# A change to a kernel

A Trainium2 kernel in raw Bass. Each change is traced through the code before it is run; then its result is given, and at the end why.

## The inputs

From the reference program:

~~~python
kernel_name = 'mk_gnn_preln_d4_gnn_r8_c2b613'
~~~

The reference program's inputs, by name, type and shape:

~~~text
x: float32 [1250, 512]
src: int32 [20000]
dst: int32 [20000]
edge_type_2: int32 [20000]
edge_weight: float32 [20000]
node_vec: float32 [1250]
L0_gnn_basis1: float32 [30, 512, 512]
L0_gnn_att1: float32 [2, 30]
L0_gnn_gate_w1: float32 [2, 512, 1]
L0_gnn_root1: float32 [512, 512]
L0_gnn_bias1: float32 [512]
L0_gnn_basis2: float32 [30, 512, 512]
L0_gnn_att2: float32 [2, 30]
L0_gnn_gate_w2: float32 [2, 512, 1]
L0_gnn_root2: float32 [512, 512]
L0_gnn_bias2: float32 [512]
L1_gnn_W0_1: float32 [512, 512]
L1_gnn_W1_1: float32 [512, 512]
L1_gnn_b1: float32 [512]
L1_gnn_W0_2: float32 [512, 512]
L1_gnn_W1_2: float32 [512, 512]
L1_gnn_b2: float32 [512]
L2_gnn_Ws_self: float32 [3, 512, 512]
L2_gnn_Ws_neigh: float32 [3, 512, 512]
L2_gnn_bs: float32 [3, 512]
L3_gnn_W: float32 [4, 512, 128]
L3_gnn_a: float32 [4, 256]
~~~

## The kernel

This version passes the check below. Parts that the changes do not touch are left out, as marked.

~~~python
from contextlib import ExitStack
import numpy as np
import concourse.bass as bass
from concourse import mybir
# ... lines 5 to 10 stand in the diff
NODES, H, EDGES, HEADS, LAT = 1250, 512, 20000, 4, 128
P = 125
NT = NODES // P
KT = H // 128
EC = EDGES // P
BUCKETS = NT * NT
CAP = 256
SLOTS = BUCKETS * CAP
CHUNKS = SLOTS // 128
BASES = 30
# ... lines 21 to 23 left out
RGCN0, RGCN1, CONV0, CONV1, SAGE0, SAGE1, SAGE2, GAT = range(8)
LAYERS = [RGCN0, RGCN1, CONV0, CONV1, SAGE0, SAGE1, SAGE2]
def is_rgcn(l):
    return l in (RGCN0, RGCN1)
def is_conv(l):
    return l in (CONV0, CONV1)
def is_sage(l):
    return l in (SAGE0, SAGE1, SAGE2)
# ... lines 32 to 35 left out
def build(nc, a, out):
    ctx = ExitStack()
    with ctx:
        def sb(name, shape, dt=F32):
            return ctx.enter_context(nc.sbuf_tensor(name, shape, dt))
        def sem(name):
            return ctx.enter_context(nc.semaphore(name))
        def scratch(name, shape, dt):
            return nc.dram_tensor(name, shape, dt, kind="Internal").ap()
# ... lines 45 to 68 stand in the diff
        stage_c = h_all[:, 5:8, :].rearrange("p a b -> p (a b)")[:, 0:1250].bitcast(BF16).rearrange("p (n k c) -> p n k c", n=2, k=NT)
        wts = sb("wts", [128, 3, KT, H])
        hT = sb("hT", [128, 2, KT, P])
        bias = sb("bias", [128, 2, H])
        work = sb("work", [128, 8, H])
        zt = work[:, 0:2]
# ... lines 75 to 80 stand in the diff
        slot = edges[0:P, 640:800].bitcast(I32)
        table = edges[:, 800:1600].rearrange("p (j f) -> p j f", f=4)
        iota4 = edges[:, 0:256].bitcast(BF16).rearrange("p (c j) -> p c j", j=4)
        node_bf = edges[:, 1600:1800].bitcast(BF16).rearrange("p (v j) -> p v j", v=2)
        coef_bf = edges[:, 1800:2200].bitcast(BF16).rearrange("p (v j) -> p v j", v=4)
# ... lines 86 to 92 left out
        rel_node = edges[0:P, 1760:2080].rearrange("p (v c) -> p v c", v=2)
        tile_base = edges[0:P, 2080:2080 + NT]
        rest_row = work[:, :, :].rearrange("p a b -> p (a b)")[0:P, 1024:1024 + NODES].bitcast(BF16).rearrange("p (v c) -> p v c", v=2)
        ident = sb("ident", [128, 128])
        hT_flat = hT[:, :, :, :].rearrange("p a k c -> p (a k c)")
# ... lines 98 to 103 stand in the diff
        att = sb("att", [128, 2, 2 * BASES])
        gate_w = sb("gate_w", [128, 2, KT, 2])
        gates = sb("gates", [128, 2, 2])
        score_w = sb("score_w", [128, KT, 8])
        node_scale = sb("node_scale", [128, NT])
        inv_deg = sb("inv_deg", [128, NT])
# ... lines 110 to 113 left out
        ps = ctx.enter_context(nc.psum_tensor("ps", [128, 8, 512], F32))
        const_ready = sem("const_ready")
        edge_in = sem("edge_in")
        dve_step = sem("dve_step")
        pool_step = sem("pool_step")
# ... lines 119 to 122 left out
        faults_ready = sem("faults_ready")
# ... lines 124 to 132 left out
        row_stored = sem("row_stored")
        rest_in = sem("rest_in")
        rest_used = sem("rest_used")
        rest_out = sem("rest_out")
        rest_degree = sem("rest_degree")
# ... lines 138 to 143 stand in the diff
        basis2_used = sem("basis2_used")
        sum_moved = sem("sum_moved")
        diag_ready = sem("diag_ready")
# ... lines 147 to 162 left out
        zact_out = sem("zact_out")
        zvec_mm = sem("zvec_mm")
        zvec_out = sem("zvec_out")
        split_done = sem("split_done")
        agg_mm = sem("agg_mm")
# ... lines 168 to 171 left out
        hot_ready = sem("hot_ready")
        hot_used = sem("hot_used")
# ... lines 174 to 181 stand in the diff
        gat_in = sem("gat_in")
        a_in = sem("a_in")
# ... lines 184 to 192 left out
        typed_in = sem("typed_in")
# ... lines 194 to 197 left out
        expd = sem("expd")
        attn = sem("attn")
# ... lines 200 to 206 stand in the diff
        def pair_hot(m):
            def view(flat, floats):
                return flat[:, floats].bitcast(BF16).rearrange("p (v c j) -> p v c j", c=128, j=4)
            if m % 3 < 2:
                hots = view(work_flat, slice(1536 * (m % 3), 1536 * (m % 3 + 1)))
                return [hots[:, v] for v in range(6)], hots[:, 0:2], hots[:, 2:6]
# ... lines 213 to 218 stand in the diff
        first_diag = rk[0:P, 1760:1760 + P]
        same_tile = rk[0:P, 1888:1888 + P]
        later_tile = zr[0:P, 6400:6400 + P]
        drops = zr[0:P, 6528:6528 + EC]
        tails = zr[0:P, 6688:6688 + NT]
        starts = zr[0:P, 6698:6698 + NT]
        faults = zr[0:P, 6708:6708 + 4]
        skipped = zr[:, 6712:6713]
        rank = rk[0:P, 2016:2176]
        high = rk[0:P, 2176:2336]
        first_stats = rk[0:P, 2336:2336 + 6 * NT].rearrange("p (t v) -> p t v", v=6)
        first_mv = rk[0:P, 2396:2396 + 4 * NT].rearrange("p (t v) -> p t v", v=4)
        hh = zr[:, 0:NT * HEADS * (LAT + 1)].rearrange("p (t h f) -> p t h f", t=NT, h=HEADS)
        z0 = NT * HEADS * (LAT + 1)
        ad_rows = zr[:, z0:z0 + 4 * NODES].rearrange("p (h c) -> p h c", h=HEADS)
# ... lines 234 to 240 stand in the diff
        top_rows = wts_flat[0:2 * NT, 4 * NODES:4 * NODES + 2 * P].rearrange("p (n c) -> p n c", n=2)
        score_rows = wts[0:8, 1].rearrange("p k f -> p (k f)")[:, 0:NODES]
        neg_vec = work_flat[0:P, 8 * H - NODES:8 * H]
        max_t = edges[0:P, 0:NODES].rearrange("p (k c) -> p k c", k=NT)
# ... lines 245 to 271 left out
        def agg_before(l):
            return NT * l
# ... lines 274 to 284 left out
        NBAS = 2 * BASES
        EARLY = NBAS
        FIRST_STD = 18
        @block.sync
        def _(sp):
            sp.dma_start(rk[0:P, 0:160].bitcast(I32), a["src"].rearrange("(p c) -> p c", p=P)).then_inc(edge_in, 16)
# ... lines 291 to 293 left out
            def load_basis2(n):
                b, kh = divmod(n, 2)
                buffers = 4 if n < EARLY else 2
                if n >= buffers:
                    sp.wait_ge(basis2_used, n - buffers + 1)
                sp.dma_start(early_ring[:, n % 4] if n < EARLY else basis2_ring[:, n % 2],
# ... lines 300 to 313 stand in the diff
            for n in range(BEFORE_Z, EARLY):
                load_basis2(n)
            sp.wait_ge(scattered, 16 * EC)
            with sp.If(general == 0):
                sp.dma_start(table, table_d.rearrange("(p j) f -> p j f", p=128)).then_inc(table_in, 16)
                for qd in range(NT):
                    sp.wait_ge(pair_act, 5 * (qd + 1))
                    sp.dma_start(weight_d[qd], stage_w[0:P, qd % 2].rearrange("p k c -> p (k c)")).then_inc(stage_out[qd % 2], 16)
                    sp.dma_start(count_d[:, qd, :], stage_c[0:P, qd % 2].rearrange("p k c -> p (k c)")).then_inc(stage_out[qd % 2], 16)
                for n in range(2):
                    sp.wait_ge(stage_out[n], 16 * NT)
            with sp.Else():
# ... lines 326 to 328 left out
                with sp.Fori(0, NT) as qd:
                    sp.wait_ge(pair_typed, 5 * qd + 6)
# ... lines 331 to 354 stand in the diff
                load_basis2(n)
            with sp.If(general != 0):
                load_rests(RGCN1, typed_rest)
            for l in (CONV0, CONV1):
# ... lines 359 to 376 stand in the diff
            for h in range(HEADS):
# ... lines 378 to 402 left out
        def _(pool):
            pool.dma_start(att[:, 0, :], a["L0_gnn_att1"].rearrange("r b -> (r b)").partition_broadcast(128)).then_inc(att_in, 16)
            pool.dma_start(att[:, 1, :], a["L0_gnn_att2"].rearrange("r b -> (r b)").partition_broadcast(128)).then_inc(att_in, 16)
            pool.memset(ident[:, :], 0.0).then_inc(pool_step, 1)
            pool.memset(tri[:, :], 1.0).then_inc(pool_step, 1)
            pool.memset(ones_bf[:, :], 1.0).then_inc(const_ready, 1)
            pool.memset(ones_f, 1.0).then_inc(const_ready, 1)
            pool.memset(eps[:, :], LN_EPS).then_inc(const_ready, 1)
            pool.iota(iota_c[:, :], [[1, 128]], base=0, channel_multiplier=0,
                      allow_small_or_imprecise_dtypes=True).then_inc(const_ready, 1)
# ... lines 413 to 419 stand in the diff
            def load_layer(l):
                if is_rgcn(l):
                    s = str(l + 1)
                    pool.dma_start(wts[:, 2], a["L0_gnn_root" + s].rearrange("(k p) f -> p k f", p=128)).then_inc(weights_in, 16)
# ... lines 424 to 427 left out
                elif is_conv(l):
                    s = str(l - CONV0 + 1)
                    pool.dma_start(wts[:, 0], a["L1_gnn_W1_" + s].rearrange("(k p) f -> p k f", p=128)).then_inc(weights_in, 16)
                    pool.dma_start(wts[:, 2], a["L1_gnn_W0_" + s].rearrange("(k p) f -> p k f", p=128)).then_inc(weights_in, 16)
                    pool.dma_start(bias[:, l % 2], a["L1_gnn_b" + s].partition_broadcast(128)).then_inc(weights_in, 16)
                elif is_sage(l):
                    pool.dma_start(wts[:, 0], a["L2_gnn_Ws_neigh"][l - SAGE0].rearrange("(k p) f -> p k f", p=128)).then_inc(weights_in, 16)
                    pool.dma_start(wts[:, 2], a["L2_gnn_Ws_self"][l - SAGE0].rearrange("(k p) f -> p k f", p=128)).then_inc(weights_in, 16)
                    pool.dma_start(bias[:, l % 2], a["L2_gnn_bs"][l - SAGE0].partition_broadcast(128)).then_inc(weights_in, 16)
# ... lines 437 to 453 left out
            for l in LAYERS:
# ... lines 455 to 461 left out
                if l in (RGCN1, CONV1, SAGE2):
# ... lines 463 to 472 left out
                    for t in range(NT):
# ... lines 474 to 479 left out
                        if t + 2 < NT:
# ... lines 481 to 486 stand in the diff
            pool.wait_ge(agg_mm, agg_before(GAT))
            pool.memset(hh[:, :, :, LAT:LAT + 1], 1.0).then_inc(gat_in, 1)
        @block.tensor
        def _(pe):
            pe.wait_ge(const_ready, 6)
# ... lines 492 to 497 left out
            def sum_faults():
# ... lines 499 to 513 stand in the diff
                if n == 4:
# ... lines 515 to 582 left out
            def aggregate(l):
                if is_rgcn(l) or is_sage(l):
                    pe.wait_ge(split_done, splits_before(l + 1))
                else:
                    pe.wait_ge(zact_out, z_before(l + 1, act_groups))
                if l == SAGE0:
                    pe.wait_ge(deg_out, 1)
                if not is_conv(l):
                    with pe.If(general != 0):
                        rels = 2 if is_rgcn(l) else 1
                        if l:
                            pe.wait_ge(agg_out, agg_before(l))
                        first = rest_before(l) + (NT if l == SAGE0 else 0)
                        for t in range(NT):
                            if rest_tiles_before(l) + t:
                                pe.wait_ge(rest_out, rest_tiles_before(l) + t)
# ... lines 599 to 608 stand in the diff
                    g = NT * l + t
                    if g >= 2:
                        pe.wait_ge(agg_out, g - 1)
                    bank = ps[0:P, 6 + g % 2, :]
                    if is_conv(l):
                        n = (l - CONV0) * NT + t
                        pe.wait_ge(slab_in[n % 4], 16 * (n // 4 + 1))
# ... lines 616 to 630 stand in the diff
            pe.wait_ge(zvec_out, z_before(RGCN1, vec_groups))
# ... lines 632 to 647 left out
            with pe.Else():
                with pe.Fori(0, NT) as qd:
                    with pe.Fori(0, NT // 2) as qp:
                        pe.wait_ge(pair_typed, 5 * qd + qp + 1)
                        for bb in range(2):
                            def chunk(c, first, last_one):
                                pe.wait_ge(chunk_hot, (10 * qd + 2 * qp + bb) * EC + c + 2)
# ... lines 655 to 664 left out
                pe.wait_ge(pair_typed, BUCKETS // 2 + 1)
            aggregate(RGCN0)
# ... lines 667 to 684 stand in the diff
            weight_products(GAT)
            def transpose_tops(h):
                pe.wait_ge(top_ready, h + 1)
                pe.transpose(ps[0:2 * NT, top_bank(h), 256:256 + P], score2[0:P, h].rearrange("p v t -> p (v t)"),
                             ident[0:P, 0:P]).then_inc(top_transposed, 1)
            pe.wait_ge(zact_out, z_before(GAT + 1, act_groups))
# ... lines 691 to 707 left out
        @block.scalar
# ... lines 709 to 734 stand in the diff
                g = NT * l + t
                act.wait_ge(transposed, g + 1)
                if g >= 2 and l != GAT:
                    wait_tiles(act, g - 1)
                act.activation(hT_tile(g).rearrange("p k c -> p (k c)"), ps[:, g % 2, 0:KT * P], ACT.Copy).then_inc(hT_ready, 1)
            def empty_groups(l):
# ... lines 741 to 743 left out
                for t in range(NT):
# ... lines 745 to 747 left out
                    if is_rgcn(l):
                        act.wait_ge(zact_mm, q + 1)
                        act.activation(gates[0:P, t % 2, :], ps[0:P, 2 + q % 2, 0:2], ACT.Sigmoid).then_inc(zact_out, 1)
                        act.wait_ge(zact_out, q + 1)
                        q += 1
                    for r in range(2 if is_rgcn(l) else 1):
                        act.wait_ge(zact_mm, q + 1)
                        bank = ps[0:P, 2 + q % 2, :]
                        if is_conv(l):
                            act.activation(zfull[0:P, t, :], bank, ACT.Copy).then_inc(zact_out, 1)
                        elif l == GAT:
                            act.activation(hh[0:P, t, :, 0:LAT], bank.rearrange("p (h f) -> p h f", h=HEADS), ACT.Copy).then_inc(zact_out, 1)
                        else:
                            scale = gates[0:P, t % 2, r:r + 1] if is_rgcn(l) else 1.0
# ... lines 762 to 768 stand in the diff
            wait_tiles(act, NT)
            act.wait_ge(basis2_used, EARLY)
            act.activation(wts[:, 0:2].rearrange("p r k f -> p (r k f)"), early_sum.rearrange("p r k f -> p (r k f)"), ACT.Copy).then_inc(sum_moved, 1)
            def empty_pair(m):
                qd, qp = divmod(m, NT // 2)
                act.wait_ge(hot_used, m + 1)
                bank = 2 * m % 8
# ... lines 776 to 780 left out
                act.activation(typed(1), blk(1), ACT.Copy, scale=-1.0).then_inc(pair_typed, 1)
                if qp == 0 and qd >= 2:
                    act.wait_ge(stage_out[qd % 2], 32 * (qd // 2))
                act.activation(stage_c[0:P, qd % 2, 2 * qp:2 * qp + 2, :], blk(2), ACT.Copy)
                act.activation(stage_w[0:P, qd % 2, 2 * qp:2 * qp + 2, :], blk(3), ACT.Copy).then_inc(pair_act, 1)
# ... lines 786 to 828 left out
        def _(dve):
            steps = [0]
            def step(ins):
                steps[0] += 1
                ins.then_inc(dve_step, 1)
                dve.wait_ge(dve_step, steps[0])
# ... lines 835 to 846 left out
            qs, qd = quo[:, 0:EC], quo[:, EC:2 * EC]
# ... lines 848 to 859 left out
            dve.scalar_tensor_tensor(same_tile, ps[0:P, 4, 0:P], qd[:, EC - 1:EC], tri[0:P, 0:P], ALU.is_equal, ALU.mult).then_inc(tails_ready, 1)
# ... lines 861 to 864 left out
            dve.memset(faults[:, 3:4], 0.0)
            dve.wait_ge(carry_ready, 1)
            step(dve.tensor_tensor(tile_hot[:, :, 0], ps[0:P, 5, 0:NT], starts, ALU.add))
            step(dve.tensor_tensor_scan(running_row, same_row, hot_row, 0.0, ALU.mult, ALU.add))
# ... lines 869 to 876 stand in the diff
            dve.tensor_tensor(rank, rank, high, ALU.add)
            dve.wait_ge(faults_summed, 1)
            step(dve.tensor_reduce(skipped, ps[:, 4, 256:260], AX.X, ALU.add))
            dve.tensor_scalar(overflow[:, :], skipped, 0.5, None, ALU.is_ge).then_inc(overflow_ready, 1)
            step(dve.tensor_scalar(skipped, skipped, float(SLOTS), None, ALU.mult))
            dve.tensor_scalar(slot, rank, skipped[0:P], None, ALU.add).then_inc(slots_ready, 1)
# ... lines 883 to 889 left out
            def sum_basis2(n, sums):
                b, kh = divmod(n, 2)
# ... lines 892 to 894 left out
                half = early_ring[:, n % 4] if n < EARLY else basis2_ring[:, n % 2]
# ... lines 896 to 923 left out
            def one_more(l):
                if l == RGCN0 and summed[0] < EARLY:
# ... lines 926 to 931 stand in the diff
                for t in range(NT):
# ... lines 933 to 941 stand in the diff
                    dve.wait_ge(zvec_mm, qv + 1)
                    bank = ps[0:P, 4 + qv % 2, :]
                    if is_conv(l):
                        dve.scalar_tensor_tensor(selfs[0:P, t], bank, node_scale[0:P, t:t + 1], bias[0:P, l % 2, :],
                                                 ALU.mult, ALU.add).then_inc(zvec_out, 1)
                    else:
                        dve.tensor_tensor(selfs[0:P, t], bank, bias[0:P, l % 2, :], ALU.add).then_inc(zvec_out, 1)
                    one_more(l)
            def epilogue(l, t):
                g = NT * l + t
                dve.wait_ge(agg_mm, g + 1)
                bank = ps[0:P, 6 + g % 2, :]
# ... lines 954 to 974 left out
            def add_rests(l):
                if is_conv(l):
                    return
                rels = 2 if is_rgcn(l) else 1
# ... lines 979 to 988 left out
            def all_edges():
# ... lines 990 to 1011 left out
                with dve.Fori(0, NT) as qd:
                    with dve.Fori(0, NT // 2) as qp:
# ... lines 1014 to 1019 left out
                        for bb in range(2):
# ... lines 1021 to 1023 left out
                            with dve.Fori(0, EC) as c:
                                wait_marks()
                                dve.wait_ge(chunk_used, (10 * qd + 2 * qp + bb) * EC + c + 1)
                                src, dst = rel_node[:, 0, bass.ds(c, 1)], rel_node[:, 1, bass.ds(c, 1)]
# ... lines 1028 to 1032 left out
                                dve.tensor_scalar(onehots[0:P, 1, 0, :], iota_c[0:P, :], dst, raw_type[:, 0, bass.ds(c, 1)], ALU.is_equal, ALU.mult).then_inc(chunk_hot, 1)
                        dve.wait_ge(chunk_used, (10 * qd + 2 * qp + 2) * EC + 1)
                        def blk(v):
                            return ps[0:P, 0:2, v * P:(v + 1) * P]
                        def cols(ap):
                            return ap[:, bass.ds(qp * (2 * P), 2 * P)].rearrange("p (n c) -> p n c", n=2)
                        total = cols(stage_w[0:P, 1].rearrange("p k c -> p (k c)"))
                        for v in range(3):
                            if v < 2:
                                near = cols(adj[0:P, v, bass.ds(qd, 1), :].rearrange("p o n -> p (o n)"))
# ... lines 1043 to 1049 stand in the diff
                        mark(dve.tensor_copy(total, blk(0)))
                        wait_marks()
                        dve.tensor_tensor(total, total, blk(1), ALU.add)
                        dve.tensor_copy(cols(stage_w[0:P, 0].rearrange("p k c -> p (k c)")), blk(3)).then_inc(pair_typed, 1)
                    dve.wait_ge(row_stored, 96 * qd + 96)
# ... lines 1055 to 1089 left out
            dve.wait_ge(basis2_used, 2 * BASES)
            dve.engine_nop().then_inc(w2_ready, 1)
            def score_weights(n):
                v, kp = divmod(n, 2)
                if n == 0:
                    dve.wait_ge(weights_in, 16 * loads_before(GAT + 1))
# ... lines 1096 to 1100 left out
            for l in LAYERS[1:]:
                self_terms_and_splits(l)
                if l == CONV0:
# ... lines 1104 to 1110 stand in the diff
                        dve.wait_ge(rest_degree, 1)
                    step(dve.tensor_scalar(inv_deg[0:P, :], inv_deg[0:P, :], 1.0, None, ALU.max))
                    dve.reciprocal(inv_deg[0:P, :], inv_deg[0:P, :]).then_inc(deg_out, 1)
                    dve.wait_ge(deg_out, 1)
                add_rests(l)
                for t in range(NT):
# ... lines 1117 to 1125 stand in the diff
            dve.tensor_scalar(minus_dst[0:P], score[0:P, :, 0:4], -1.0, None, ALU.mult)
            dve.tensor_scalar(minus_slope_dst[0:P], score[0:P, :, 0:4], -SLOPE, None, ALU.mult)
            def tile_top(h, t):
                step(dve.tensor_tensor_reduce(max_t, adj[0:P, 0, :, t * P:(t + 1) * P], ad_rows[0:P, h, :].rearrange("p (k c) -> p k c", k=NT),
                                              1.0, NEG, ALU.add, ALU.max, top[0:P, h, t:t + 1]))
            def finish_tops(h):
                src = score[0:P, :, 4 + h]
# ... lines 1133 to 1135 left out
                dve.scalar_tensor_tensor(score2[0:P, h, 1], src, -SLOPE, top[0:P, h], ALU.mult, ALU.add).then_inc(top_ready, 1)
# ... lines 1137 to 1141 left out
            def finish_head(h):
# ... lines 1143 to 1148 left out
                for t in range(NT):
                    c0 = (t % 3) * (LAT + 1)
# ... lines 1151 to 1157 stand in the diff
                if vector_neg(i):
                    dve.tensor_scalar(neg_vec, head_rows[0:P, h % 2, 1, :], minus_slope_dst[0:P, k, h:h + 1], 0.0,
                                      ALU.add, ALU.max).then_inc(neg_ready, 1)
# ... lines 1161 to 1205 left out
~~~

## The check

Each version is built for the chip and then run in the instruction-level simulator with its race detector on. The run must end, and the outputs must be finite and agree with the reference within bounds. A version can fail by a data race, a semaphore race, a deadlock, NaN or inf, wrong values, a read of memory that it has not written, or a refusal by the build. The simulator fills memory that was never written with NaN and refuses most reads of bytes that still belong to an earlier tile.

## Change 1, to the kernel above

~~~diff
--- before.py
+++ after.py
@@ -5,6 +5,7 @@
 F32 = mybir.dt.float32
 BF16 = mybir.dt.bfloat16
 I32 = mybir.dt.int32
+F32R = mybir.dt.float32r
 ALU = mybir.AluOpType
 ACT = mybir.ActivationFunctionType
 AX = mybir.AxisListType
@@ -45,24 +46,28 @@
         table_d = scratch("edge_table", [SLOTS, 4], F32)
         weight_d = scratch("adj_weight", [NT, P, NODES], F32)
         count_d = scratch("adj_count", [P, NT, NODES], BF16)
-        typed_d = scratch("adj_typed", [P, 2, NT, NODES], BF16)
-        count_rest_d = scratch("count_rest", [P, NT, NODES], BF16)
+        sum_d = scratch("adj_sum", [P, NT, NODES], BF16)
+        count_rest_d = scratch("count_rest", [P, NT, NODES], F32)
         typed_rest_d = scratch("typed_rest", [P, 2, NT, NODES], BF16)
         total_d = scratch("count_total", [P, NT, NODES], F32)
         x_d = scratch("x_resid", [3, NODES, H], F32)
         hin_d = scratch("conv_in", [NODES, H], F32)
         rows_d = scratch("gat_rows", [2, 8, NODES], F32)
+        big_at = -(-nc.sbuf_base // 32) * 32
         big = sb("big", [128, 12500 + NT * H])
         adj = big[:, 0:12500].bitcast(BF16).rearrange("p (r k n) -> p r k n", r=2, k=NT)
         selfs = big[:, 12500:].rearrange("p (t f) -> p t f", t=NT)
+        counts = nc.alloc_sbuf_tensor_at("counts", [128, NT, NODES], F32R, offset=big_at)
+        zr_at = -(-nc.sbuf_base // 32) * 32
         zr = sb("zr", [128, 15360])
+        z_parts = nc.alloc_sbuf_tensor_at("z_parts", [128, 2, NT, H], F32R, offset=zr_at)
         parts = zr[:, :].bitcast(BF16).rearrange("p (r s k f) -> p r s k f", r=2, s=3, k=NT)
         zfull = zr[:, 0:NT * H].rearrange("p (k f) -> p k f", k=NT)
         tile_hot = zr[0:P, 0:NT * EC].rearrange("p (k c) -> p k c", k=NT)
         same_dst = zr[0:P, 1600:1600 + NT * EC].rearrange("p (k c) -> p k c", k=NT)
         running = zr[0:P, 3200:3200 + NT * EC].rearrange("p (k c) -> p k c", k=NT)
         chosen = zr[0:P, 4800:4800 + NT * EC].rearrange("p (k c) -> p k c", k=NT)
-        basis_ring = zr[:, 8000:8000 + 4096].rearrange("p (n k f) -> p n k f", n=4, k=2)
+        basis_ring = zr[:, 8000:8000 + 4096].rearrange("p (n c f) -> p n c f", n=4, c=2)
         rk = zr[:, 12096:15360]
         h_all = sb("h_all", [128, NT, H])
         stage_w = h_all[:, 0:5, :].rearrange("p a b -> p (a b)")[:, 0:2500].rearrange("p (n k c) -> p n k c", n=2, k=NT)
@@ -75,6 +80,7 @@
         xin = work[:, 2:4]
         hin = work[:, 4:6]
         ht_tmp = work[:, 6:8]
+        ones_r = sb("ones_r", [128, 2], F32R)
         onehots = work[:, :, :].rearrange("p a b -> p (a b)").bitcast(BF16)[:, 0:2 * 6 * 128].rearrange("p (n v c) -> p n v c", n=2, v=6)
         edges = sb("edges", [128, 2240])
         rec = edges[0:P, 0:640].rearrange("p (c f) -> p c f", f=4)
@@ -98,6 +104,9 @@
         diag = hT_flat[:, 0:512].rearrange("p (n c) -> p n c", n=4)
         tri = hT_flat[:, 512:640]
         ones_f = hT_flat[:, 640:768]
+        ident_pair = hT_flat[:, 768:832]
+        att_pair = hT_flat[:, 832:832 + BASES].rearrange("p (j r) -> p j r", r=2)
+        count_slab = edges[0:P, 0:NODES].rearrange("p (k c) -> p k c", k=NT)
         rest_slab = hT_flat[0:P, 0:625].bitcast(BF16).rearrange("p (k c) -> p k c", k=NT)
         iota_c = sb("iota_c", [128, 128], BF16)
         ones_bf = sb("ones_bf", [128, EC], BF16)
@@ -138,6 +147,7 @@
         total_in = sem("total_in")
         table_in = sem("table_in")
         att_in = sem("att_in")
+        pairs_ready = sem("pairs_ready")
         basis_in = [sem(f"basis_in{n}") for n in range(4)]
         basis_used = sem("basis_used")
         basis2_in = [sem(f"basis2_in{n}") for n in range(4)]
@@ -174,8 +184,10 @@
         pair_act = sem("pair_act")
         pair_typed = sem("pair_typed")
         stage_out = [sem(f"stage_out{n}") for n in range(2)]
-        typed_stored = sem("typed_stored")
-        count_in = sem("count_in")
+        typed_summed = sem("typed_summed")
+        sum_stored = sem("sum_stored")
+        ones_ready = sem("ones_ready")
+        counts_in = sem("counts_in")
         slab_in = [sem(f"slab_in{n}") for n in range(4)]
         deg_mm = sem("deg_mm")
         deg_out = sem("deg_out")
@@ -200,7 +212,6 @@
         attn_used = sem("attn_used")
         head_out = sem("head_out")
         stored = sem("stored")
-        gat_typed = sem("gat_typed")
         work_flat = work[:, :, :].rearrange("p a b -> p (a b)")
         h_flat = h_all[:, :, :].rearrange("p a b -> p (a b)")
         wts_flat = wts[:, :, :, :].rearrange("p r k f -> p (r k f)")
@@ -213,6 +224,7 @@
             nodes = view(h_flat, slice(8 * H, 9 * H))
             coefs = view(work_flat, slice(3072, 4096))
             return [nodes[:, v] for v in range(2)] + [coefs[:, v] for v in range(4)], nodes, coefs
+        stage_rest = h_flat[0:P, 5 * H + NODES // 2:5 * H + NODES // 2 + NODES]
         def slab(n):
             return big[0:P, 5 * NODES + NODES * (n % 4):5 * NODES + NODES * (n % 4 + 1)]
         bucket = rk[0:P, 1600:1760]
@@ -234,7 +246,6 @@
         neg_t = zr[:, z0 + 4 * NODES:z0 + 6 * NODES].rearrange("p (n c) -> p n c", n=2)
         attn_t = zr[:, z0 + 6 * NODES:z0 + 8 * NODES].rearrange("p (n c) -> p n c", n=2)
         hT_gat = zr[:, 10360:10360 + H * NT * P // 128].rearrange("p (t k c) -> p t k c", t=NT, k=KT)
-        type1_in = zr[0:P, 7680:7680 + 5 * NODES].bitcast(BF16).rearrange("p (k n) -> p k n", k=NT)
         pos_t = h_flat[:, 0:3 * NODES].rearrange("p (n c) -> p n c", n=3)
         total_row = h_flat[0:P, 3 * NODES:4 * NODES]
         head_rows = wts_flat[:, 0:4 * NODES].rearrange("p (n v c) -> p n v c", n=2, v=2)
@@ -300,14 +311,16 @@
                              a["L0_gnn_basis2"][b].rearrange("(k p) f -> p k f", p=128)[:, 2 * kh:2 * kh + 2, :]
                              ).then_inc(basis2_in[n % 4], 16)
             for n in range(NBAS):
-                kh, b = divmod(n, BASES)
+                kh, m = divmod(n, BASES)
                 if n == 8:
                     sp.dma_start(h_all[0:P], a["x"].rearrange("(t p) f -> p t f", p=P)).then_inc(first_x_in, 16)
                 if n >= 4:
                     sp.wait_ge(basis_used, n - 3)
-                sp.dma_start(basis_ring[:, n % 4],
-                             a["L0_gnn_basis1"][b].rearrange("(k p) f -> p k f", p=128)[:, 2 * kh:2 * kh + 2, :]
-                             ).then_inc(basis_in[n % 4], 16)
+                c0 = 4 * kh + 2 * (m % 2)
+                for b in range(2):
+                    sp.dma_start(basis_ring[64 * b:64 * b + 64, n % 4],
+                                 a["L0_gnn_basis1"][m - m % 2 + b].rearrange("(c i) f -> i c f", i=64)[:, c0:c0 + 2, :]
+                                 ).then_inc(basis_in[n % 4], 16)
                 if FIRST_BASIS2 <= n < FIRST_BASIS2 + BEFORE_Z:
                     load_basis2(n - FIRST_BASIS2)
             general = overflowed(sp)
@@ -331,24 +344,23 @@
                     sp.dma_start(weight_d[bass.ds(qd, 1)].rearrange("o p n -> p (o n)"), stage_w[0:P, 0].rearrange("p k c -> p (k c)")).then_inc(row_stored, 16)
                     sp.dma_start(total_d[:, bass.ds(qd, 1), :].rearrange("p o n -> p (o n)"), stage_w[0:P, 1].rearrange("p k c -> p (k c)")).then_inc(row_stored, 16)
                     sp.dma_start(count_d[:, bass.ds(qd, 1), :].rearrange("p o n -> p (o n)"), stage_c[0:P, 0].rearrange("p k c -> p (k c)")).then_inc(row_stored, 16)
-                    sp.dma_start(count_rest_d[:, bass.ds(qd, 1), :].rearrange("p o n -> p (o n)"), stage_c[0:P, 1].rearrange("p k c -> p (k c)")).then_inc(row_stored, 16)
+                    sp.dma_start(count_rest_d[:, bass.ds(qd, 1), :].rearrange("p o n -> p (o n)"), stage_rest).then_inc(row_stored, 16)
                     for r in range(2):
                         sp.dma_start(typed_rest_d[:, r, bass.ds(qd, 1), :].rearrange("p o n -> p (o n)"), rest_row[:, r, :]).then_inc(row_stored, 16)
                 sp.wait_ge(row_stored, 96 * NT)
             def load_rests(l, src):
+                to = count_slab if is_sage(l) else rest_slab
                 wait_tiles(sp, NT * (l + 1))
                 rels = 2 if is_rgcn(l) else 1
                 for n in range(NT * rels if l != SAGE0 else 2 * NT):
                     t, r = divmod(n % NT if l == SAGE0 else n, rels)
                     if rest_before(l) + n:
                         sp.wait_ge(rest_used, rest_before(l) + n)
-                    sp.dma_start(rest_slab, src(r, t)).then_inc(rest_in, 16)
+                    sp.dma_start(to, src(r, t)).then_inc(rest_in, 16)
             def typed_rest(r, t):
                 return typed_rest_d[:, r, :, t * P:(t + 1) * P]
             def count_rest(r, t):
                 return count_rest_d[:, t, :].rearrange("p (k c) -> p k c", k=NT)
-            sp.wait_ge(pair_typed, NT * NT // 2)
-            sp.dma_start(typed_d, adj[0:P]).then_inc(typed_stored, 16)
             with sp.If(general != 0):
                 load_rests(RGCN0, typed_rest)
             for n in range(EARLY, NBAS):
@@ -359,18 +371,17 @@
                 for t in range(NT):
                     n = (l - CONV0) * NT + t
                     if n == 0:
-                        sp.wait_ge(agg_mm, agg_before(CONV0))
-                        sp.wait_ge(typed_stored, 16)
-                        sp.dma_start(adj[0:P, 0], count_d).then_inc(count_in, 16)
+                        sp.wait_ge(typed_summed, 1)
+                        sp.dma_start(sum_d, adj[0:P, 0]).then_inc(sum_stored, 16)
                     if n >= 4:
                         sp.wait_ge(agg_mm, agg_before(CONV0) + n - 3)
                     sp.dma_start(slab(n), weight_d[t]).then_inc(slab_in[n % 4], 16)
-            sp.dma_start(type1_in, typed_d[:, 1]).then_inc(typed_in, 16)
-            sp.wait_ge(agg_mm, agg_before(SAGE0))
-            sp.dma_start(adj[0:P, 1], typed_d[:, 0]).then_inc(typed_in, 16)
             with sp.If(general != 0):
                 for l in (SAGE0, SAGE1, SAGE2):
                     load_rests(l, count_rest)
+            sp.wait_ge(agg_mm, agg_before(GAT))
+            sp.dma_start(adj[0:P, 0], count_d).then_inc(typed_in, 16)
+            sp.dma_start(adj[0:P, 1], sum_d).then_inc(typed_in, 16)
             sp.wait_ge(score_row, 1)
             sp.dma_start(rows_d[0], score_rows).then_inc(rows_stored, 16)
             sp.wait_ge(rows_stored, 16)
@@ -413,7 +424,9 @@
             pool.memset(table, -1.0).then_inc(pool_step, 1)
             pool.wait_ge(pool_step, 3)
             pool.affine_select(out=ident[:, :], in_=ident[:, :], compare_op=ALU.not_equal, fill=1.0,
-                               base=0, pattern=[[-1, 128]], channel_multiplier=1).then_inc(const_ready, 1)
+                               base=0, pattern=[[-1, 128]], channel_multiplier=1).then_inc(pool_step, 1)
+            pool.wait_ge(pool_step, 4)
+            pool.tensor_tensor(ident_pair, ident[:, 0:64], ident[:, 64:128], ALU.add).then_inc(const_ready, 1)
             pool.affine_select(out=tri[:, :], in_=tri[:, :], compare_op=ALU.is_gt, fill=0.0,
                                base=0, pattern=[[1, 128]], channel_multiplier=-1).then_inc(const_ready, 1)
             pool.dma_start(table_d.rearrange("(p j) f -> p j f", p=128), table).then_inc(table_clear, 16)
@@ -481,6 +494,12 @@
                             load(t + 2)
                     if l == RGCN1:
                         pool.wait_ge(hin_stored, 16 * NT)
+                        pool.wait_ge(agg_mm, agg_before(CONV0))
+                        pool.tensor_tensor(adj[0:P, 0], adj[0:P, 0], adj[0:P, 1], ALU.add).then_inc(typed_summed, 1)
+                    if l == CONV1:
+                        pool.wait_ge(sum_stored, 16)
+                        pool.wait_ge(agg_mm, agg_before(SAGE0))
+                        pool.dma_start(counts[0:P, :, :], count_d).then_inc(counts_in, 16)
             pool.wait_ge(x_stored[0], 16 * 15)
             pool.wait_ge(x_stored[1], 16 * 15)
             pool.dma_start(selfs[0:P], x_d[2].rearrange("(t p) f -> p t f", p=P)).then_inc(x3_in, 16)
@@ -499,15 +518,15 @@
                 pe.wait_ge(faults_ready, 1)
                 pe.matmul(ps[:, 4, 256:260], lhsT=ones_f[0:P, :], rhs=faults, start=True, stop=True).then_inc(faults_summed, 1)
             for n in range(NBAS):
-                kh, b = divmod(n, BASES)
+                kh, m = divmod(n, BASES)
+                j, q = divmod(m, 2)
                 if n == BASES:
                     pe.wait_ge(combined_out, 1)
-                pe.wait_ge(basis_in[n % 4], 16 * (n // 4 + 1))
-                pe.wait_ge(diag_ready, n + 1)
-                for r in range(2):
-                    for k in range(2):
-                        last = pe.matmul(ps[:, 2 * r + k, :], lhsT=diag[:, 2 * (n % 2) + r, :], rhs=basis_ring[:, n % 4, k, :],
-                                         start=(b == 0), stop=(b == BASES - 1))
+                pe.wait_ge(basis_in[n % 4], 32 * (n // 4 + 1))
+                pe.wait_ge(diag_ready, n // 2 + 1)
+                for c in range(2):
+                    last = pe.matmul(ps[:, 2 * q + c, :], lhsT=diag[:, n // 2 % 4, :], rhs=basis_ring[:, n % 4, c, :],
+                                     start=(j == 0), stop=(j == BASES // 2 - 1))
                 last.then_inc(basis_used, 1)
                 if n == 1:
                     spread_firsts()
@@ -599,10 +618,11 @@
                             for r in range(rels):
                                 pe.wait_ge(rest_in, 16 * (first + t * rels + r + 1))
                                 for k in range(NT):
-                                    for s in range(3):
-                                        last = pe.matmul(ps[0:P, 6, :], lhsT=rest_slab[:, k, :], rhs=parts[0:P, r, s, k, :],
+                                    for s in range(3 if is_rgcn(l) else 2):
+                                        last = pe.matmul(ps[0:P, 6, :], lhsT=(rest_slab if is_rgcn(l) else count_slab)[:, k, :],
+                                                         rhs=parts[0:P, r, s, k, :] if is_rgcn(l) else z_parts[0:P, s, k, :].bitcast(F32),
                                                          start=(r == 0 and k == 0 and s == 0),
-                                                         stop=(r == rels - 1 and k == NT - 1 and s == 2))
+                                                         stop=(r == rels - 1 and k == NT - 1 and s == (2 if is_rgcn(l) else 1)))
                                 last.then_inc(rest_used, 1)
                         pe.wait_ge(rest_out, rest_tiles_before(l) + NT)
                 for t in range(NT):
@@ -616,15 +636,18 @@
                         for k in range(NT):
                             last = pe.matmul(bank, lhsT=slab(n)[:, k * P:(k + 1) * P], rhs=zfull[0:P, k, :],
                                              start=(k == 0), stop=(k == NT - 1))
+                    elif is_rgcn(l):
+                        for r in range(2):
+                            for k in range(NT):
+                                for s in range(3):
+                                    last = pe.matmul(bank, lhsT=adj[0:P, r, k, t * P:(t + 1) * P], rhs=parts[0:P, r, s, k, :],
+                                                     start=(r == 0 and k == 0 and s == 0),
+                                                     stop=(r == 1 and k == NT - 1 and s == 2))
                     else:
-                        rels = 2 if is_rgcn(l) else 1
-                        for r in range(rels):
-                            for k in range(NT):
-                                lhsT = adj[0:P, r, k, t * P:(t + 1) * P] if is_rgcn(l) else adj[0:P, 0, t, k * P:(k + 1) * P]
-                                for s in range(3):
-                                    last = pe.matmul(bank, lhsT=lhsT, rhs=parts[0:P, r, s, k, :],
-                                                     start=(r == 0 and k == 0 and s == 0),
-                                                     stop=(r == rels - 1 and k == NT - 1 and s == 2))
+                        for k in range(NT):
+                            for s in range(2):
+                                last = pe.matmul(bank, lhsT=counts[0:P, t, k * P:(k + 1) * P], rhs=z_parts[0:P, s, k, :],
+                                                 start=(k == 0 and s == 0), stop=(k == NT - 1 and s == 1))
                     last.then_inc(agg_mm, 1)
             weight_products(RGCN0)
             pe.wait_ge(zact_out, z_before(RGCN1, act_groups))
@@ -667,18 +690,19 @@
             for l in LAYERS[1:]:
                 weight_products(l)
                 if l == SAGE0:
-                    pe.wait_ge(count_in, 16)
+                    pe.wait_ge(counts_in, 16)
+                    pe.wait_ge(ones_ready, 1)
                     pe.wait_ge(agg_out, agg_before(SAGE0))
                     for t in range(NT):
                         for k in range(NT):
-                            last = pe.matmul(ps[0:P, 6, t:t + 1], lhsT=adj[0:P, 0, t, k * P:(k + 1) * P], rhs=ones_bf[0:P, 0:1],
+                            last = pe.matmul(ps[0:P, 6, 2 * t:2 * t + 2], lhsT=counts[0:P, t, k * P:(k + 1) * P], rhs=ones_r[0:P, :],
                                              start=(k == 0), stop=(k == NT - 1))
                     last.then_inc(deg_mm, 1)
                     with pe.If(general != 0):
                         for t in range(NT):
                             pe.wait_ge(rest_in, 16 * (rest_before(l) + t + 1))
                             for k in range(NT):
-                                last = pe.matmul(ps[0:P, 7, t:t + 1], lhsT=rest_slab[:, k, :], rhs=ones_bf[0:P, 0:1],
+                                last = pe.matmul(ps[0:P, 7, t:t + 1], lhsT=count_slab[:, k, :], rhs=ones_r[0:P, 0:1].bitcast(F32),
                                                  start=(k == 0), stop=(k == NT - 1))
                             last.then_inc(rest_used, 1)
                 aggregate(l)
@@ -709,26 +733,32 @@
         def _(act):
             act.wait_ge(const_ready, 6)
             act.wait_ge(att_in, 32)
+            for b in range(2):
+                half = slice(64 * b, 64 * b + 64)
+                last = act.activation(att_pair[half], att[half, 0, :].rearrange("p (r j b) -> p j r b", r=2, b=2)[:, :, :, b], ACT.Copy)
+                last.then_inc(pairs_ready, 1)
+            act.wait_ge(pairs_ready, 2)
             def copy_half(kh):
                 act.wait_ge(basis_used, BASES * (kh + 1))
                 for r in range(2):
-                    last = act.activation(wts[:, r, 2 * kh:2 * kh + 2, :], ps[:, 2 * r:2 * r + 2, :], ACT.Copy)
+                    for c in range(2):
+                        last = act.activation(wts[64 * c:64 * c + 64, r, 2 * kh:2 * kh + 2, :],
+                                              ps[64 * r:64 * r + 64, c:4:2, :], ACT.Copy)
                 last.then_inc(combined_out, 1)
             def std(q):
                 act.wait_ge(var_ready, q + 1)
                 act.activation(mv[0:P, 2:3], mv[0:P, 1:2], ACT.Sqrt, bias=eps[0:P, :]).then_inc(std_ready, 1)
-            for n in range(NBAS):
-                b = n % BASES
-                if n >= 2:
-                    act.wait_ge(basis_used, n - 1)
-                if n == BASES:
+            for d in range(BASES):
+                if d >= 4:
+                    act.wait_ge(basis_used, 2 * (d - 3))
+                if d == BASES // 2:
                     copy_half(0)
-                if n == FIRST_STD:
+                if d == FIRST_STD // 2:
                     act.wait_ge(first_var, 1)
                     act.activation(first_mv[:, :, 2], first_mv[:, :, 1], ACT.Sqrt, bias=eps[0:P, :]).then_inc(first_std, 1)
                 for r in range(2):
-                    last = act.activation(diag[:, 2 * (n % 2) + r, :], ident[:, :], ACT.Copy,
-                                          scale=att[:, 0, r * BASES + b:r * BASES + b + 1])
+                    last = act.activation(diag[:, d % 4, 64 * r:64 * r + 64], ident_pair, ACT.Copy,
+                                          scale=att_pair[:, d % (BASES // 2), r:r + 1])
                 last.then_inc(diag_ready, 1)
             copy_half(1)
             def copy_hT(l, t):
@@ -762,7 +792,8 @@
                             if s >= 2:
                                 act.wait_ge(split_done, s - 1)
                             act.activation(zt[0:P, s % 2], bank, ACT.Copy, scale=scale)
-                            act.activation(parts[0:P, r, 0, t, :], bank, ACT.Copy, scale=scale).then_inc(zact_out, 1)
+                            high = parts[0:P, r, 0, t, :] if is_rgcn(l) else z_parts[0:P, 0, t, :]
+                            act.activation(high, bank, ACT.Copy, scale=scale).then_inc(zact_out, 1)
                             s += 1
                         q += 1
             empty_groups(RGCN0)
@@ -869,8 +900,8 @@
             step(dve.tensor_copy(tile_hot[:, :, 0], starts))
             step(dve.tensor_tensor(chosen, running, tile_hot, ALU.mult))
             step(dve.tensor_reduce(rank, chosen.rearrange("p k c -> p c k"), AX.X, ALU.add))
-            step(dve.tensor_scalar(drops, rank, CAP + 0.5, None, ALU.is_ge))
-            dve.tensor_reduce(faults[:, 2:3], drops, AX.X, ALU.max).then_inc(faults_ready, 1)
+            step(dve.tensor_scalar(high, rank, CAP + 0.5, None, ALU.is_ge))
+            dve.tensor_reduce(faults[:, 2:3], high, AX.X, ALU.max).then_inc(faults_ready, 1)
             step(dve.tensor_scalar(high, rank, 128.5, -float(128 * CHUNKS - 1), ALU.is_ge, ALU.mult))
             step(dve.scalar_tensor_tensor(high, bucket, 2.0, high, ALU.mult, ALU.add))
             step(dve.tensor_scalar(rank, rank, -1.0, float(CHUNKS), ALU.add, ALU.mult))
@@ -926,6 +957,7 @@
                     sum_basis2(summed[0], early_sum)
                     summed[0] += 1
             dve.wait_ge(node_in, 16)
+            dve.tensor_copy(ones_r[:, :], ones_bf[:, 0:2]).then_inc(ones_ready, 1)
             def self_terms_and_splits(l):
                 s = splits_before(l)
                 dve.wait_ge(weights_in, 16 * loads_before(l + 1))
@@ -933,9 +965,12 @@
                     q = z_before(l, act_groups) + act_groups(l) * t
                     for r in range(0 if is_conv(l) else 2 if is_rgcn(l) else 1):
                         dve.wait_ge(zact_out, q + (2 if is_rgcn(l) else 1) + r)
-                        step(dve.tensor_tensor(zt[0:P, s % 2], zt[0:P, s % 2], parts[0:P, r, 0, t, :], ALU.subtract))
-                        step(dve.tensor_copy(parts[0:P, r, 1, t, :], zt[0:P, s % 2]))
-                        dve.tensor_tensor(parts[0:P, r, 2, t, :], zt[0:P, s % 2], parts[0:P, r, 1, t, :], ALU.subtract).then_inc(split_done, 1)
+                        if is_sage(l):
+                            dve.tensor_tensor(z_parts[0:P, 1, t, :], zt[0:P, s % 2], z_parts[0:P, 0, t, :], ALU.subtract).then_inc(split_done, 1)
+                        else:
+                            step(dve.tensor_tensor(zt[0:P, s % 2], zt[0:P, s % 2], parts[0:P, r, 0, t, :], ALU.subtract))
+                            step(dve.tensor_copy(parts[0:P, r, 1, t, :], zt[0:P, s % 2]))
+                            dve.tensor_tensor(parts[0:P, r, 2, t, :], zt[0:P, s % 2], parts[0:P, r, 1, t, :], ALU.subtract).then_inc(split_done, 1)
                         s += 1
                         one_more(l)
                     qv = z_before(l, vec_groups) + t
@@ -1043,7 +1078,7 @@
                                 rest = cols(rest_row[:, v, :])
                             else:
                                 near = cols(stage_c[0:P, 0].rearrange("p k c -> p (k c)"))
-                                rest = cols(stage_c[0:P, 1].rearrange("p k c -> p (k c)"))
+                                rest = cols(stage_rest)
                             mark(dve.tensor_copy(near, blk(v)))
                             wait_marks()
                             mark(dve.tensor_tensor(rest, blk(v), near, ALU.subtract))
@@ -1104,7 +1139,7 @@
                     dve.wait_ge(hin_stored, 16 * NT)
                 if l == SAGE0:
                     dve.wait_ge(deg_mm, 1)
-                    step(dve.tensor_copy(inv_deg[0:P, :], ps[0:P, 6, 0:NT]))
+                    step(dve.tensor_copy(inv_deg[0:P, :], ps[0:P, 6, 0:2 * NT:2]))
                     with dve.If(general != 0):
                         dve.wait_ge(rest_used, rest_before(l) + NT)
                         dve.tensor_tensor(inv_deg[0:P, :], inv_deg[0:P, :], ps[0:P, 7, 0:NT], ALU.add).then_inc(rest_degree, 1)
@@ -1117,9 +1152,7 @@
                     epilogue(l, t)
                     if l == SAGE2 and 1 <= t <= 4:
                         score_weights(t - 1)
-                if l == SAGE1:
-                    dve.wait_ge(typed_in, 32)
-                    dve.tensor_tensor(adj[0:P, 1], adj[0:P, 1], type1_in, ALU.add).then_inc(gat_typed, 1)
+            dve.wait_ge(typed_in, 32)
             step(dve.tensor_scalar(adj[0:P, 0], adj[0:P, 0], 0.0, NEG, ALU.is_equal, ALU.mult))
             dve.wait_ge(score_mm, NT)
             step(dve.tensor_copy(score[0:P].rearrange("p t v -> p (t v)"), ps[0:P, 4, 0:8 * NT]))
@@ -1151,7 +1184,6 @@
                     x = selfs[0:P, t, h * LAT:(h + 1) * LAT]
                     last = dve.scalar_tensor_tensor(x, ps[0:P, b0 + t // 3, c0:c0 + LAT], rden[0:P, t:t + 1], x, ALU.mult, ALU.add)
                 last.then_inc(head_out, 1)
-            dve.wait_ge(gat_typed, 1)
             dve.wait_ge(x3_in, 16)
             def smaller(i):
                 h, k = divmod(i, NT)
~~~

### Trace

1. Hunks in diff order.
- F32R is defined.
- DRAM scratch: `sum_d` replaces `typed_d`, and `count_rest_d` becomes F32.
- Aliases: `counts` over `big`, `z_parts` over `zr`. `basis_ring` axes are renamed.
- New buffers: `ones_r`, `ident_pair`, `att_pair`, `count_slab`, `stage_rest`.
- Semaphores: `pairs_ready`, `typed_summed`, `sum_stored`, `ones_ready`, `counts_in` come in; `typed_stored`, `count_in`, `gat_typed` go.
- sync: basis1 loads as two 64-partition DMAs; the conv slab prelude; GAT loads moved to the end of SAGE.
- pool: `ident_pair`, the adjacency sum, the `counts` load.
- tensor: paired basis product; SAGE over F32R; degree in two columns per tile.
- scalar: `att_pair`, `diag` per pair, `copy_half`, SAGE high part.
- vector: `high` in place of `drops`, `ones_r`, SAGE split, strided degree read, moved `typed_in` wait.

2. Basis product, shapes. For n=0: kh=0, m=0, c0=0; basis 0 goes to partitions 0..63 and basis 1 to 64..127, chunks 0,1. n=1: the same two bases, chunks 2,3. n=31: kh=1, m=1, c0=6. The matmul writes bank `2*q + c`, which is the chunk within the half. `diag` column 64r+i holds att(2j+b, r) at row 64b+i, because `ident_pair` is one where p%64 = i. So output row 64r+i sums both bases of relation r, and j=0..14 covers 30 bases. `start=(j == 0)` fires once per bank per kh.

3. `copy_half`: `ps[64r:64r+64, c:4:2]` takes chunks c and c+2, which are k=0 and k=1, to partitions 64c. Row k*128+64c+i matches chunk 2k+c. All four blocks of `wts` are filled for both r. `combined_out` rises on the last of four activations on a FIFO engine, and PE waits for it at n=30 before restarting banks 0..3.

4. Rings. Basis: two increments of 16 per trip; PE waits `32 * (n // 4 + 1)`; n=0 gives 32, n=4 gives 64, n=59 gives 480 = 15 loads of 32. Slot reuse waits `basis_used >= n-3`, so no later load can fill an earlier count. Diag: d=4 overwrites slot 0 after `basis_used >= 2`, which is n=0,1, its users. d=29 waits 52, past n=51, the last use of d=25. PE asks `n // 2 + 1`: n=59 asks 30, and 30 are issued. Could d=15 stall? It waits `basis_used` 30 in `copy_half(0)`; PE reaches 30 with diags 0..14. d=9 waits `first_var`; x is loaded by sync at n=8, needing `basis_used` 5 at most, which diags 0..2 permit.

5. Constants. `hT_flat` holds 2*4*125 = 1000 floats; `ident_pair` ends at 832, `att_pair` at 862, clear of `ones_f` (640..768). `const_ready` loses ident's increment and gains `ident_pair`'s, so it stays 6. Ident's write raises `pool_step` to 4, awaited before the add. `pairs_ready` rises inside the loop, twice, and ACT waits 2. hT tiles overwrite these bytes after `copy_half(1)`, which waits `basis_used` 60, hence every diag. Later uses of `pool_step` in left-out lines cannot be checked.

6. `high` replaces `drops`. The reduce reads `high` with no wait before the next instruction rewrites it. Is that a race? It is a write after a read on VectorE; the Trainium skill's VectorE page says an unheld later op may start early, and warns only about stale read-after-write, while the queue is strict FIFO. The printed `overflow` instruction reads `skipped` and the next rewrites it without a wait in the same manner. The writer cannot overtake the reader's stream, element for element. The first write of `high` is stepped before the reduce.

7. Adjacency sum. Pool waits `agg_mm >= 20`, so PE has finished both halves, then adds into `adj[0:P, 0]`. Sync waits `typed_summed` before storing `sum_d` and before loading slabs, which lie at floats 6250..11250, inside adj half 1. Thus the pool's read of half 1 precedes slab 0. The dropped `typed_stored` wait guarded a store that no longer exists.

8. `counts` (12500 floats, exactly below `selfs`) is loaded after `sum_stored` 16 and `agg_mm` 40; slabs' last reader is tile 39. BF16 to F32R is a cast, issued from GpSimd, where the DMA page permits it. `count_d` was completed before sync left its branch, and sync's later `sum_d` reaches pool through `sum_stored`. PE waits `counts_in` 16 and `ones_ready`. No cycle: agg 40 needs nothing from pool after its CONV1 tile loop as printed; the loop's interior is left out.

9. `z_parts`: 2*10*512 = 10240 floats of `zr`. Its first half covers `zfull`; SAGE0's first write follows a weight product placed after `aggregate(CONV1)` on PE, whose matmuls complete in order. `hT_gat` starts at 10360, clear of it. `ad_rows` (5160..10160) comes after score rows, which need SAGE2 complete; `hh` is written after PE's SAGE2 products or after `agg_mm` 70.

10. SAGE numerics. ACT writes the high part rounded to F32R, DVE the residual; `split_done` still rises once per tile, as before. Counts are small integers. Two residual terms keep agreement far inside what three bf16 terms gave. Both operands of each main matmul are F32R and were written through F32R tensors by ACT, DVE or the casting DMA. Degree uses columns 2t,2t+1 of bank 6; each start clears bits only, not finished data, and `0:2 * NT:2` reads the ten even columns.

11. GAT loads. Sync waits `agg_mm` 70, then loads `count_d` and `sum_d` over `counts`. Is `sum_d` landed? PE's SAGE passes waited `counts_in`, which pool issued after `sum_stored`, so agg 70 implies it. DVE waits `typed_in` 32 before touching `adj[0:P, 0]`, and this also covers the removed `gat_typed`. Half 1 holds the same bf16 sum as before.

12. General branch. `stage_rest` spans h floats 3185..4435, past `stage_c` slot 0 (ends 3185) and beyond the old 3810 end. Bytes 3810..4435 lie where `nodes` sits, but that is the other branch. `count_slab` occupies edges 0..1250 long after edge use; `max_t` takes over only in GAT. Where `early_ring` lies is left out.

13. Space. Printed allocations: 70480+61440+20480+24576+4000+4096+16384+8960+512+256+320+480 = 211984 bytes, plus about 352 padded for the small tables, 212336, against about 212,800. Four lines of small tensors are unseen, so the total cannot be formed; growth is `ones_r`, 8 bytes, 32 padded.

14. Weighing. No printed line yields a fault. The riskiest new access is the `counts` load over both adjacency halves, closed by `pool.wait_ge(sum_stored, 16)` with `pool.wait_ge(agg_mm, agg_before(SAGE0))`. Residual risk is a builder refusal over F32R operands, aliasing or tight space. The forecast is a pass.

Verdict before the run: it passes the check (chance of passing: 77 in 100).

### Result

The version failed with a data race.

~~~text
RaceCondition: Single-core race (core 0)
WRITE(zr) without proper synchronization with prior op READ(zr) which is DVE instruction #36, but this WRITE is only synchronized with DVE instructions through #35.
Prior Instruction I-11028 : DVE TensorReduce wait:S[dve_step]>=21 out=[dt.float32@zr_set+6710:[[15360, 125], [1, 1]]] in=[dt.float32@zr_set+14272:[[15360, 125], [1, 160]]] op=AluOpType.max axis=AxisListType.X  update:S[faults_ready]++1
Current Instruction I-11029 : DVE TensorScalarPtr out=[dt.float32@zr_set+14272:[[15360, 125], [1, 160]]] in=[dt.float32@zr_set+14112:[[15360, 125], [1, 160]], 128.5, -25599] op0=AluOpType.is_ge reverse0=False op1=AluOpType.mult reverse1=False apply_transpose=False is_tensor_scalar_addr=False is_scalar_tensor_tensor=False is_tensor_tensor_scan=False negate_second_output=False  update:S[dve_step]++1
~~~

## Trying a fix

The prior operation, DVE instruction #36 (I-11028), is the max reduce into `faults[:, 2:3]`. It reads `zr` from 14272 for 160 columns: `rk` starts at 12096 and `high` at 2176 within it. I-11029 is the next `tensor_scalar`, which writes that same span from `rank` at 14112. Its ordering reaches only #35. The reduce's own completion raises `faults_ready`, which VectorE does not await. Step 6 saw this pair and trusted queue order. Replacing `drops`, a separate range, with `high` set it off. A repair that keeps the shared buffer must put the reduce's completion before the overwrite. Waiting on `faults_ready` does that and keeps the shared buffer. The `overflow`/`skipped` pair already stood in the passing version; no other changed printed line repeats the slip.

~~~diff
--- before.py
+++ after.py
@@ -903,4 +903,5 @@
             step(dve.tensor_scalar(high, rank, CAP + 0.5, None, ALU.is_ge))
             dve.tensor_reduce(faults[:, 2:3], high, AX.X, ALU.max).then_inc(faults_ready, 1)
+            dve.wait_ge(faults_ready, 1)
             step(dve.tensor_scalar(high, rank, 128.5, -float(128 * CHUNKS - 1), ALU.is_ge, ALU.mult))
             step(dve.scalar_tensor_tensor(high, bucket, 2.0, high, ALU.mult, ALU.add))
~~~

The wait orders the reduce's read before the next write of `high`. It needs only the increment of the preceding VectorE instruction, so it adds no cycle, and the wait of TensorE for count 1 stays satisfied. No space or semaphore is added. The main risk is a later fault hidden by the early stop, in the aliases `counts` and `z_parts`, the GAT loads, or left-out lines. The printed orderings there appear closed, so a pass is likely. Chance of passing: 82 in 100.

The patched version passed the check.

The run confirms that the unawaited reduce was the one fault the check met; the patched version was not run on a chip. `dve.wait_ge(faults_ready, 1)` cures it: the read completes before the rewrite. It keeps the merge of `drops` into `high`. The other hunks passed only together, so none is proven alone.

## Why change 1 failed

The deciding rule comes from the message: the write of `high` must be synchronized with the reduce's earlier read of the same bytes, and queue order alone does not count for this pair. Before the change the reduce read `drops`, so the write that followed it touched other bytes.

Whether a chip is harmed is not settled. The Trainium skill's VectorE page measures stale reads after writes and says that a next operation that is not held starts earlier than a full drain.

The trace in hindsight. Step 6 found the exact pair and closed it wrongly: "The writer cannot overtake the reader's stream, element for element." That was assumed from "the queue is strict FIFO", which gives an order of issue and not the completion of a read before the next instruction's write.

The step also leaned on precedent, the `overflow` line reading `skipped` before its unwaited rewrite. Those lines do stand in the passing kernel, but why the checker accepts them is not shown, so they license nothing for `high`.

The printed code showed the danger: `step` adds `dve.wait_ge(dve_step, steps[0])` between VectorE instructions, while the reduce is outside `step`. Step 14's "No printed line yields a fault" falls with step 6.

In step 13 the small-table padding omits `ones_r` and the 16 bytes that round `big` to 32; about 212384 is nearer, still below about 212,800. Step 12 is loose: of floats (not bytes) 3810..4435 only 4096..4435 lie in `nodes`, which starts at `8 * H`. Step 10's "Two residual terms" is one high part and one residual, and nothing printed supports "far inside what three bf16 terms gave"; the patched version's pass shows only that the outputs agree within bounds.

To carry over. When a change merges a scratch buffer into another on VectorE, check each reader that is outside the waiting helper against the next write of the merged buffer: a semaphore that only another engine waits on does not order that write, unless VectorE waits, before the write, for something which that engine raises after its own wait.
